# A change to a kernel

A Trainium2 kernel in raw Bass. Each change is traced through the code before it is run; then its result is given, and at the end why.

## The inputs

From the reference program:

~~~python
kernel_name = 'mk_seq_preln_d1_jaxref_r8_4e3b61'
~~~

The reference program's inputs, by name, type and shape:

~~~text
L0_attn_in_seq: float32 [16, 256, 128]
L0_attn_t_k: float32 [128, 128]
L0_attn_t_v: float32 [128, 128]
L0_attn_t_q: float32 [128, 128]
L0_attn_W1: float32 [32, 128]
L0_attn_b1: float32 [32]
L0_attn_W2: float32 [128, 32]
L0_attn_b2: float32 [128]
L0_ffn_attn_norm_w: float32 [128]
L0_ffn_ffn_norm_w: float32 [128]
L0_ffn_qkv_w: float32 [128, 1536]
L0_ffn_qkv_b: float32 [1536]
L0_ffn_proj_w: float32 [1024, 128]
L0_ffn_proj_b: float32 [128]
L0_ffn_attn_sink: float32 [16]
L0_ffn_gate_w: float32 [128, 32]
L0_ffn_gate_b: float32 [32]
L0_ffn_W_up: float32 [32, 128, 256]
L0_ffn_W_down: float32 [32, 128, 128]
~~~

## The kernel

This version passes the check below. Parts that the changes do not touch are left out, as marked.

~~~python
from contextlib import ExitStack
import concourse.bass as bass
import concourse.mybir as mybir
F32 = mybir.dt.float32
BF16 = mybir.dt.bfloat16
I32 = mybir.dt.int32
U32 = mybir.dt.uint32
ALU = mybir.AluOpType
ACT = mybir.ActivationFunctionType
AX = mybir.AxisListType
P = 128
SEQS, TOK, D = 16, 256, 128
TPS = TOK // P
TILES = SEQS * TPS
# ... lines 15 to 17 left out
HEADS, KV, DH = 16, 4, 64
# ... lines 19 to 25 left out
EXPERTS, TOPK, DFF = 32, 4, 128
# ... lines 27 to 33 left out
GROUP = 4
# ... lines 35 to 42 left out
def tiles(ap):
    return ap.rearrange("p (t d) -> p t d", t=TPS)
# ... lines 45 to 47 left out
def after(eng, sem, value):
    if not isinstance(value, int) or value > 0:
        eng.wait_ge(sem, value)
# ... lines 51 to 62 left out
def with_sink(cols):
    return slice(cols.start, cols.stop + 1)
# ... lines 65 to 68 left out
def send_pick(m, par, c):
    m["nc"].gpsimd.indirect_dma_start(
        m["xs"], bass.IndirectOffsetOnAxis(ap=m["slot"][:, par, c:c + 1], axis=0),
        m["h2"][:, par, c // TOPK, :], None).then_inc(m["sent"][par], 16)
def program(nc, a, out):
    with ExitStack() as ctx:
        def sb(name, shape, dt=F32):
            return ctx.enter_context(nc.sbuf_tensor(name, shape, dt))
        m = {"nc": nc, "a": a, "out": out}
        m["x"] = sb("x_all", [P, TILES, D])
        m["ident"] = sb("ident_sb", [P, P])
        m["before"] = sb("before_bf", [P, P], BF16)
        m["ones_bf"] = sb("ones_bf", [P, P], BF16)
        m["rope"] = sb("rope_sb", [P, TPS, 2, HALF])
        m["neghalf"] = sb("neghalf", [P, TILES])
        m["wqkv"] = sb("wqkv_sb", [P, QKV])
        m["wproj"] = sb("wproj_sb", [P, PAIRS, D])
        m["norms"] = sb("norms_sb", [P, 2])
        m["gate"] = sb("gate_sb", [P, EXPERTS])
# ... lines 88 to 94 left out
        m["pick_row"] = sb("pick_row", [P, TILES, TOPK])
# ... lines 96 to 122 left out
def loads(m):
    a, x = m["a"], m["x"]
    signals = {
# ... lines 126 to 136 left out
        "small_loaded": [
            (m["mask_f"][:], a["mask"]), (m["before_f"][:], a["before"]),
            (m["bias_f"][:], a["bias"].rearrange("(p c) -> p c", p=NB_ROWS)),
# ... lines 140 to 143 left out
        "attn_loaded": [
            (m["norms"][:], a["norms"]),
# ... lines 146 to 148 left out
            (m["gate"][:], a["gate"])],
# ... lines 150 to 178 left out
            nc.gpsimd.memset(m["ones"][:], 1.0)
            nc.gpsimd.memset(m["masksum"][:], 0.0)
            nc.gpsimd.memset(m["upto"][:], 1.0)
def layers(m):
    nc, x, ident = m["nc"], m["x"], m["ident"]
    fast, fast2, b1 = m["fast"], m["fast2"], m["b1"]
    with ExitStack() as ctx:
        def sb(name, shape, dt=F32):
            return ctx.enter_context(nc.sbuf_tensor("l_" + name, shape, dt))
        def ps(name):
# ... lines 189 to 194 stand in the diff
        h, r, rT = sb("h", [P, TPS, P]), sb("r", [P, TPS, D]), sb("rT", [P, TOK])
        a_tok, expo, tanh, num, den, inv, cdf, apdf = (
            sb(n, [P, TPS, HID]) for n in "a_tok expo tanh num den inv cdf apdf".split())
        da = sb("da", [P, TPS, P])
        filler = sb("filler", [P, 512], BF16)
# ... lines 200 to 206 stand in the diff
        qT = sb("qT", [P, 2, PAIRS, TOK])
        kpad = sb("kpad", [P, 2, 2, 2, TOK])
        vv = sb("vv", [P, 2, TPS, KV * DH])
        nm, sums, rec = (sb(n, [P, 2, 4]) for n in "nm sums rec".split())
        masked = sb("masked", [P, UNITS, ROW])
        prob, probT = sb("prob", [P, 2, ROW]), sb("probT", [P, 2, 512])
        yT = sb("yT", [P, 2, PAIRS, TOK])
        xx, x2 = (sb(n, [P, TPS, D]) for n in "xx x2".split())
        ss, h2T = sb("ss", [P, TPS]), sb("h2T", [P, TOK])
        glog, top, idx = sb("glog", [P, TPS, EXPERTS]), sb("top", [P, TPS, 8]), sb("idx", [P, TPS, 8], U32)
# ... lines 217 to 223 left out
        side_q, side_f, side_g = ps("side_q"), ps("side_f"), ps("side_g")
        names = (
            "filled cleared part constants bias_in ready stat0 rs0 xn xT_ps xT z_ps zT a_ps aT az_ps a_tok z expo gelu tanh slope apdf sloped "
            "rT_ps rT hr_ps h r dh_ps da g_ps w out_ps x1 "
            "stat small norms hn hn_ps hT qkv_ps cos sin added qk_ps qk_out v_out "
            "s_ps nm exped rec normed t_ps probT y_ps yT "
            "proj_ps xx x2 ss rms2 h2 h2_ps h2T gate_ps glog top w_in wexp wrec idx idxf hot picked rank_ps "
# ... lines 231 to 233 left out
        def live(k):
            return 0 <= k < SEQS
# ... lines 236 to 240 left out
        def tile_of(q, t):
            return bass.ds(q * TPS + t, 1)
# ... lines 243 to 250 left out
        def _(sp):
# ... lines 252 to 262 left out
            for e0 in range(0, EXPERTS, 8):
                rows = nc.values_load_multi_w_load_instructions(
                    m["pad_i"][0:1, e0:e0 + 8], engines=[sp.engine], min_val=0, max_val=ROWS - PAD_ROWS)[1]
                for r in rows:
                    sp.dma_start(m["xs"][bass.ds(r, PAD_ROWS), :].rearrange("(p k) d -> p k d", p=P),
                                 m["zeros"][:]).then_inc(m["padded"], 16)
        @block.tensor
        def _(pe):
            mm, tr = nc.tensor.matmul, nc.tensor.transpose
            def bias(dst, c0, c1):
                mm(dst, m["ones_bf"][:], m["bias3"][:, c0:c1], start=True, stop=False)
            def scores(n, par, u):
# ... lines 275 to 284 left out
                after(pe, s["nm"], done - 3)
# ... lines 286 to 293 left out
            def turn_probs(n, par, u):
# ... lines 295 to 297 left out
                after(pe, s["yT"], done - 2)
# ... lines 299 to 310 left out
                    for hh in range(2):
                        g = 2 * g2 + hh
                        blk = 2 * hh + k if second else 2 * k + hh
                        dst = turned[u % 2][hh * DH:(hh + 1) * DH, 0:P] if second else \
                            turned[u % 2][hh * DH:(hh + 1) * DH, k * P:(k + 1) * P]
                        ins = mm(dst, vv[:, ap, k if second else 0, g * DH:(g + 1) * DH],
                                 probT[:, u % 2, blk * P:(blk + 1) * P],
                                 start=(k == 0 or not second), stop=(k == 1 or not second))
                ins.then_inc(s["y_ps"], 1)
            def x_turn(n, par):
                F = n
                if not live(F):
                    return
                after(pe, s["hT"], n - 1)
                pe.wait_ge(s["xn"], F * TPS + TPS)
                for t in range(TPS):
                    ins = tr(side_f[:, t * P:(t + 1) * P], xn[:, t, :], ident[:])
                ins.then_inc(s["xT_ps"], 1)
            def z_products(n, par):
                F, O = n, n - 1
                if not (live(F) or live(O)):
                    return
                if live(F):
                    pe.wait_ge(s["xT"], F + 1)
                    ins = mm(side_f[:, 0:TOK], m["tkT"][:], xnT[:, par, :], start=True, stop=True)
                else:
                    pe.wait_ge(s["hT"], O)
                if live(O):
                    ins = mm(side_f[:, TOK:], m["tqT"][:], xnT[:, 1 - par, :], start=True, stop=True)
                ins.then_inc(s["z_ps"], 1)
            def a_products(n, par):
# ... lines 342 to 345 left out
                after(pe, s["w"], 3 * n)
                if live(F):
                    ins = mm(side_f[:, 0:TOK], fast[:, 0, :], zT[:, 0, :], start=True, stop=True)
                if live(O):
                    ins = mm(side_f[:, TOK:], fast[:, 0, :], zT[:, 1, :], start=True, stop=True)
                ins.then_inc(s["a_ps"], 1)
            def z_rows(n, par):
# ... lines 353 to 356 left out
                for t in range(TPS):
                    mm(side_f[:, TOK + t * P:TOK + (t + 1) * P], xnT[:, par, t * P:(t + 1) * P], m["tkT"][:],
                       start=True, stop=True)
                for t in range(TPS):
                    ins = tr(side_f[:, t * P:(t + 1) * P], aT[:, 0, t * P:(t + 1) * P], ident[:])
                ins.then_inc(s["az_ps"], 1)
            def residual_cols(n, par):
# ... lines 364 to 368 left out
                mm(side_f[:, 0:TOK], dkvT[:], xnT[:, par, :], start=True, stop=False)
                pe.wait_ge(s["gelu"], n + 1)
                mm(side_f[:, 0:TOK], fast2[:], hT2[:, 0, :], start=False, stop=True).then_inc(s["rT_ps"], 1)
            def residual_rows(n, par):
# ... lines 373 to 376 left out
                for t in range(TPS):
                    dst, tok = side_f[:, TOK + t * P:TOK + (t + 1) * P], slice(t * P, (t + 1) * P)
                    mm(dst, xnT[:, par, tok], dkvT[:], start=True, stop=False)
                    mm(dst, hT2[:, 0, tok], fast2[:], start=False, stop=True)
                for t in range(TPS):
                    ins = tr(side_f[:, t * P:(t + 1) * P], hT2[:, 0, t * P:(t + 1) * P], ident[:])
                ins.then_inc(s["hr_ps"], 1)
            def hidden_grad(n, par):
# ... lines 385 to 389 left out
                for t in range(TPS):
                    ins = mm(side_f[:, t * HID:(t + 1) * HID], rT[:, t * P:(t + 1) * P], fast[:, 1, 0:HID],
                             start=True, stop=True)
                ins.then_inc(s["dh_ps"], 1)
            def output(n, par):
# ... lines 395 to 397 left out
                after(pe, s["da"], n + 1 if live(n) else 0)
                if not live(n):
                    pe.wait_ge(s["gelu"], n + 1)
                for t in range(TPS):
                    dst, tok = side_f[:, t * P:(t + 1) * P], slice(t * P, (t + 1) * P)
# ... lines 403 to 405 left out
            def gradients(n, par):
# ... lines 407 to 412 left out
                for t in range(TPS):
                    mm(side_f[:, HID:2 * HID], r[:, t, :], h[:, t, 0:HID], start=(t == 0), stop=(t == TPS - 1))
                for t in range(TPS):
                    mm(side_f[:, P:2 * P], h[:, t, :], r[:, t, :], start=(t == 0), stop=(t == TPS - 1))
                for t in range(TPS):
                    mm(side_f[:, 0:HID], z[:, t, :], da[:, t, 0:HID], start=(t == 0), stop=(t == TPS - 1))
                for t in range(TPS):
                    ins = mm(side_f[:, 2 * P:2 * P + 1], da[:, t, :], h[:, t, HID:HID + 1],
                             start=(t == 0), stop=(t == TPS - 1))
                ins.then_inc(s["g_ps"], 1)
            def norm_turn(n, par):
# ... lines 424 to 430 left out
                pe.wait_ge(s["hn"], O * TPS + TPS)
                for t in range(TPS):
                    ins = tr(side_f[:, t * P:(t + 1) * P], hn[:, t, :], ident[:])
                ins.then_inc(s["hn_ps"], 1)
            def qkv(n, par, c):
# ... lines 436 to 446 left out
                after(pe, s["qk_out"], N * CHUNKS + c - (1 if n == 2 else 0))
                bias(dst[:], part * 512, (part + 1) * 512)
# ... lines 449 to 460 left out
            def project(t, k):
                def stage(n, par):
# ... lines 463 to 465 left out
                    cols = slice(t * P, (t + 1) * P)
                    if t == 1 and k == 0:
                        after(pe, s["place"], B)
                    pe.wait_ge(s["yT"], B * UNITS + UNITS - t * (3 - 2 * k))
                    if k == 0:
                        bias(side_g[:, cols], QKV, QKV + D)
                    for p in range(4 * k, 4 * k + 4):
                        ins = mm(side_g[:, cols], yT[:, par, p, cols], m["wproj"][:, p, :], start=False,
# ... lines 474 to 484 left out
            def gate(n, par):
# ... lines 486 to 489 left out
                for t in range(TPS):
                    cols = slice(t * EXPERTS, (t + 1) * EXPERTS)
                    bias(side_g[:, cols], QKV + D, QKV + D + EXPERTS)
                    ins = mm(side_g[:, cols], h2T[:, t * P:(t + 1) * P], m["gate"][:], start=False, stop=True)
                ins.then_inc(s["gate_ps"], 1)
            def ranks(n, par):
# ... lines 496 to 499 left out
                for t in range(TPS):
                    cols = slice(t * EXPERTS, (t + 1) * EXPERTS)
                    mm(side_g[:, cols], m["ones_bf"][:], m["masksum"][:], start=True, stop=False)
                    if t == 1:
                        mm(side_g[:, cols], m["ones_bf"][:], picked[:, 0, :], start=False, stop=False)
                    ins = mm(side_g[:, cols], m["before"][:], picked[:, t, :], start=False, stop=True)
                if B == PAD_SEQ:
                    cols = slice(TPS * EXPERTS, (TPS + 1) * EXPERTS)
                    mm(side_g[:, cols], m["ones_bf"][:], m["masksum"][:], start=True, stop=False)
                    mm(side_g[:, cols], m["ones_bf"][:], picked[:, 0, :], start=False, stop=False)
                    ins = mm(side_g[:, cols], m["ones_bf"][:], picked[:, 1, :], start=False, stop=True)
                ins.then_inc(s["rank_ps"], 1)
            side = {0: [x_turn, project(1, 0)], 1: [z_products, project(1, 1)], 2: [a_products, project(0, 0)],
                    3: [z_rows, project(0, 1)], 5: [residual_cols], 6: [residual_rows, h2_turn],
                    7: [hidden_grad, gate], 8: [output], 9: [ranks], 10: [gradients], 11: [norm_turn]}
            def keep_clock(count, bank):
                for _ in range(count):
                    mm(bank[:], m["ones_bf"][:], filler[:], start=True, stop=True)
            def iteration(n, par):
                for u in range(UNITS):
                    scores(n, par, u + 2)
                    if n == 2 and u == 0:
                        qkv(n, par, 0)
                    if n == 2 and u % 2 == 0 and u < UNITS - 2:
                        qkv(n, par, u // 2 + 1)
                    elif n != 2 and u % 2 == 0:
                        qkv(n, par, u // 2)
                    if u > 5 and u % 2 == 1:
                        values(n, par, u - 1)
                    for stage in side.get(u, []):
# ... lines 530 to 544 left out
        def _(v):
            V = nc.vector
            def quotients(n, par, u):
# ... lines 548 to 550 left out
                cols = unit(u)[2]
                b, w = u % 2, cols.stop - cols.start
# ... lines 553 to 555 left out
                for j in range(w):
                    ins = V.tensor_scalar(prob[:, b, head_cols(u, j)], prob[:, b, head_cols(u, j)],
                                          rec[:, b, j:j + 1], None, ALU.mult)
                ins.then_inc(s["normed"], 1)
            def minima(n, par, u):
                A, ap, u, done = at_unit(n, par, u)
                if not live(A):
                    return
                cols = unit(u)[2]
                b, w = u % 2, cols.stop - cols.start
                keys = 512 // w
                v.wait_ge(s["s_ps"], done)
                for j in range(w):
                    ins = V.tensor_tensor_reduce(
                        out=masked[:, u, head_cols(u, j)], in0=score[u % 3][:, j * keys:(j + 1) * keys],
                        in1=m["mask_f"][:, 2 * P - keys:2 * P], scale=-0.125,
# ... lines 572 to 587 stand in the diff
                    return
                lo, hi = (0 if live(F) else TOK), (512 if live(O) else TOK)
                v.wait_ge(s["a_ps"], n + 1)
                V.tensor_scalar(aT[:].rearrange("p a t -> p (a t)")[:, lo:hi], side_f[:, lo:hi], b1[:], TINY,
                                ALU.add, ALU.add).then_inc(s["aT"], 1)
            def a_rows(n, par):
                F = n
                if not live(F):
# ... lines 596 to 602 stand in the diff
                V.reciprocal(inv[:], a_tok[:]).then_inc(s["slope"], 1)
            def slope_pdf(n, par):
                F = n
                if not live(F):
                    return
                v.wait_ge(s["tanh"], F + 1)
                V.tensor_scalar(den[:], tanh[:], 1.0, None, ALU.add).then_inc(s["slope"], 1)
                V.tensor_scalar(num[:], tanh[:], -INV_SQRT_2PI, INV_SQRT_2PI, ALU.mult, ALU.add) \
                    .then_inc(s["slope"], 1)
                v.wait_ge(s["slope"], 6 * F + 2)
                V.reciprocal(den[:], den[:]).then_inc(s["slope"], 1)
                v.wait_ge(s["slope"], 6 * F + 3)
                V.tensor_tensor(num[:], num[:], a_tok[:], ALU.mult).then_inc(s["slope"], 1)
                v.wait_ge(s["slope"], 6 * F + 5)
                V.tensor_tensor(apdf[:], num[:], den[:], ALU.mult).then_inc(s["apdf"], 1)
            def slope_cdf(n, par):
                F = n
                if not live(F):
# ... lines 621 to 627 stand in the diff
                v.wait_ge(s["slope"], 6 * F + 6)
                V.tensor_tensor(cdf[:], cdf[:], apdf[:], ALU.add).then_inc(s["sloped"], 1)
            def hidden_grad(n, par):
                F = n
                if not live(F):
                    return
                v.wait_ge(s["sloped"], F + 1)
                v.wait_ge(s["dh_ps"], F + 1)
                V.tensor_tensor(da[:, :, 0:HID], tiles(side_f[:, 0:TPS * HID]), cdf[:], ALU.mult).then_inc(s["da"], 1)
            def output(n, par):
                O = n - 1
                if not live(O):
                    return
                v.wait_ge(s["out_ps"], O + 1)
                xt = x[:, bass.ds(O * TPS, TPS), :]
                V.tensor_tensor(xt, tiles(side_f[:, 0:TOK]), xt, ALU.add).then_inc(s["x1"], 1)
                v.wait_ge(s["x1"], O + 1)
                for t in range(TPS):
                    V.bn_stats(stats[:, t, :], x[:, tile_of(O, t), :].squeeze(1)).then_inc(s["stat"], 1)
# ... lines 647 to 660 stand in the diff
                    return
                v.wait_ge(s["g_ps"], F + 1)
                V.scalar_tensor_tensor(out=fast[:, :, 0:HID], in0=side_f[:, 0:2 * HID].rearrange("p (a k) -> p a k", a=2),
                                       scalar=GRAD_SCALE, in1=fast[:, :, 0:HID],
                                       op0=ALU.mult, op1=ALU.add).then_inc(s["w"], 1)
                V.scalar_tensor_tensor(out=fast2[:], in0=side_f[:, P:2 * P], scalar=GRAD_SCALE,
                                       in1=fast2[:], op0=ALU.mult, op1=ALU.add).then_inc(s["w"], 1)
                V.scalar_tensor_tensor(out=b1[:], in0=side_f[:, 2 * P:2 * P + 1], scalar=GRAD_SCALE,
                                       in1=b1[:], op0=ALU.mult, op1=ALU.add).then_inc(s["w"], 1)
            def rope(n, par, c):
# ... lines 671 to 674 left out
                if n == 2 and c == 0:
                    v.wait_ge(m["attn_loaded"], ATTN_LOADS * 16)
                v.wait_ge(s["qkv_ps"], N * CHUNKS + c + 1)
                after(v, s["qk_ps"], N * CHUNKS + c - 1)
                src = chunk_bank(n, c)[:, 0:heads * DH].rearrange("p (h a f) -> p h a f", h=heads, a=2)
                cos = m["rope"][:, t, 0, :][:, None, None, :].broadcast_to([P, heads, 2, HALF])
                sin = m["rope"][:, t, 1, :][:, None, :].broadcast_to([P, heads, HALF])
                dc = t_cos[:, c % 2, 0:heads * DH].rearrange("p (h a f) -> p h a f", h=heads, a=2)
                dn = t_sin[:, c % 2, 0:heads * DH].rearrange("p (h a f) -> p h a f", h=heads, a=2)
                V.tensor_tensor(dc, src, cos, ALU.mult).then_inc(s["cos"], 1)
# ... lines 685 to 697 stand in the diff
                    return
                v.wait_ge(s["xx"], TPS * B + TPS)
                after(v, s["x_sum"], B)
                v.wait_ge(s["proj_ps"], 4 * B + 4)
                V.tensor_tensor(x2[:], tiles(side_g[:, 0:TOK]), xx[:], ALU.add).then_inc(s["x2"], 1)
                v.wait_ge(s["x2"], B + 1)
                for t in range(TPS):
                    V.tensor_tensor_reduce(out=prod[:, t].rearrange("p k e -> p (k e)"), in0=x2[:, t, :], in1=x2[:, t, :], scale=1.0,
                                           scalar=0.0, op0=ALU.mult, op1=ALU.add,
                                           accum_out=ss[:, t:t + 1]).then_inc(s["ss"], 1)
            def h2_rows(n, par):
# ... lines 709 to 711 left out
                after(v, sent[par], (B - par) * (TPS * TOPK * 8))
                v.wait_ge(s["rms2"], 2 * B + 2)
                for t in range(TPS):
                    V.tensor_scalar(h2[:, par, t, 0:D], x2[:, t, :], ss[:, t:t + 1], None, ALU.mult).then_inc(s["h2"], 1)
                V.tensor_copy(h2[:, par, :, D + TOPK:D + 2 * TOPK], m["pick_row"][:, bass.ds(B * TPS, TPS), :])
            def pick(n, par):
# ... lines 718 to 727 left out
                V.tensor_scalar(ntop[:], top[:, :, 0], -1.0, None, ALU.mult).then_inc(s["w_in"], 1)
                for t in range(TPS):
                    V.max_index(idx[:, t, :], top[:, t, :], glog[:, t, :]).then_inc(s["idx"], 1)
            def one_hot(n, par):
# ... lines 732 to 746 left out
            def places(n, par):
# ... lines 748 to 759 left out
            def slots(n, par):
                B = n - 4
                if not live(B):
                    return
                v.wait_ge(s["prod"], B + 1)
                slotf = h2[:, par, :, D:D + TOPK]
                V.tensor_reduce(slotf, prod[:], AX.X, ALU.add).then_inc(s["slotf"], 1)
                v.wait_ge(s["wrec"], B + 1)
                V.tensor_tensor(h2[:, par, :, D + 2 * TOPK:WIDE], wexp[:],
                                wrec[:, :, None].broadcast_to([P, TPS, TOPK]), ALU.mult)
# ... lines 770 to 784 stand in the diff
                    if n == 0 and 3 <= u < 11:
                        if u == 3:
                            v.wait_ge(m["x_loaded"], X_LOADS * 16)
                        input_stats(4 * u - 10, min(4 * u - 6, TILES))
                    if n == 0 and u == 4:
                        constants()
                    for stage in side.get(u, []):
                        stage(n, par)
            def input_stats(first, last):
                for t in range(first, last):
                    V.bn_stats(stats0[:, t, :], x[:, t, :]).then_inc(s["stat0"], 1)
                v.wait_ge(s["stat0"], first + last)
                for t in range(first, last):
                    V.bn_aggr(mv0[:, t, :], stats0[:, t, :]).then_inc(s["stat0"], 1)
            def constants():
                v.wait_ge(m["small_loaded"], SMALL_LOADS * 16)
                src = m["bias_f"]
                for k in range(3):
                    V.tensor_copy(part[:, k, :], src[:]).then_inc(s["part"], 1)
                    if k < 2:
                        v.wait_ge(s["part"], 2 * k + 1)
                        V.tensor_tensor(rest[:, k, :], src[:], part[:, k, :], ALU.subtract).then_inc(s["part"], 1)
                        v.wait_ge(s["part"], 2 * k + 2)
                        src = rest[:, k, :]
                V.tensor_copy(m["before"][:], m["before_f"][:])
                V.tensor_scalar(m["base_e"][:], m["iota_e"][:], float(REGION), None, ALU.mult)
                V.tensor_scalar(m["negsink"][:], m["negsink"][:], -1.0, None, ALU.mult).then_inc(s["constants"], 1)
                v.wait_ge(s["constants"], 1)
                for u in range(UNITS):
                    cols = unit(u)[2]
                    w = cols.stop - cols.start
                    rows = masked[:, u, 0:w * (512 // w + SINK)].rearrange("p (j k) -> p j k", j=w)
                    V.tensor_copy(rows[:, :, 512 // w], m["negsink"][:, cols])
            V.memset(h[:], 0.0)
            V.memset(da[:], 0.0)
            V.memset(hT2[:], 0.0).then_inc(s["cleared"], 1)
            v.wait_ge(s["cleared"], 1)
            V.memset(hT2[HID:HID + 1, :, :], 1.0).then_inc(s["ready"], 1)
            v.wait_ge(m["first_loaded"], FIRST_LOADS * 16)
# ... lines 824 to 831 stand in the diff
            A_ = nc.scalar
            def exps(n, par, u):
                A, ap, u, done = at_unit(n, par, u)
                if not live(A):
                    return
                _, second, cols = unit(u)
                b, w = u % 2, cols.stop - cols.start
                act.wait_ge(s["nm"], done)
                after(act, s["t_ps"], done - 2)
                for j in range(w):
                    cols = with_sink(head_cols(u, j))
                    ins = A_.activation(prob[:, b, cols], masked[:, u, cols], ACT.Exp, bias=nm[:, b, j:j + 1],
                                        scale=-1.0, accum_out=sums[:, b, j:j + 1])
                ins.then_inc(s["exped"], 1)
            def take_probs(n, par, u):
# ... lines 847 to 850 left out
                after(act, s["y_ps"], done - 2)
                A_.copy(probT[:, u % 2, :], turned[u % 2][:]).then_inc(s["probT"], 1)
            def take_y(n, par, u):
                A, ap, u, done = at_unit(n, par, u)
                if not live(A):
                    return
                pairs, second, _ = unit(u)
                act.wait_ge(s["y_ps"], done)
                if second:
                    A_.copy(yT[:, ap, pairs[0], P:TOK], turned[u % 2][:, 0:P]).then_inc(s["yT"], 1)
# ... lines 861 to 866 stand in the diff
                act.wait_ge(s["xT_ps"], n + 1)
                A_.copy(xnT[:, par, :], side_f[:, 0:TOK]).then_inc(s["xT"], 1)
            def zT_out(n, par):
                F, O = n, n - 1
                if not (live(F) or live(O)):
                    return
                lo, hi = (0 if live(F) else 1), (2 if live(O) else 1)
                act.wait_ge(s["z_ps"], n + 1)
                A_.copy(zT[:, lo:hi, :], side_f[:].rearrange("p (a t) -> p a t", a=2)[:, lo:hi, :]) \
                    .then_inc(s["zT"], 1)
            def gelus(n, par):
# ... lines 878 to 882 left out
                A_.activation(hT2[0:HID, lo:hi, :], aT[0:HID, lo:hi, :], ACT.Gelu).then_inc(s["gelu"], 1)
                if live(F):
                    act.wait_ge(s["expo"], F + 1)
                    A_.activation(tanh[:], expo[:], ACT.Tanh).then_inc(s["tanh"], 1)
            def rT_out(n, par):
# ... lines 888 to 890 left out
                A_.copy(rT[:], side_f[:, 0:TOK]).then_inc(s["rT"], 1)
            def hT_out(n, par):
# ... lines 893 to 897 left out
                after(act, s["qkv_ps"], O * CHUNKS)
                act.wait_ge(s["hn_ps"], O + 1)
                A_.activation(hT[:], side_f[:, 0:TOK], ACT.Copy, scale=m["norms"][:, 0:1]).then_inc(s["hT"], 1)
            def v_out(n, par, c):
# ... lines 902 to 905 left out
                after(act, s["y_ps"], (N - 1) * UNITS)
                A_.copy(vv[:, par, c, :], chunk_bank(n, c)[:, KV * DH:2 * KV * DH]).then_inc(s["v_out"], 1)
            def qk_out(n, par, c):
# ... lines 909 to 914 left out
                if c < 2:
                    for half in range(2):
                        rows = slice(half * DH, (half + 1) * DH)
                        ins = A_.copy(kpad[rows, par, :, half, tok],
                                      chunk_bank(n, c)[rows, 0:2 * P].rearrange("p (g t) -> p g t", g=2))
                else:
                    p0 = 4 * (c // 2 - 1)
                    ins = A_.copy(qT[:, par, p0:p0 + 4, tok], chunk_bank(n, c)[:].rearrange("p (b t) -> p b t", b=4))
                ins.then_inc(s["qk_out"], 1)
            def h2T_out(n, par):
                B = n - 4
                if not live(B):
                    return
                act.wait_ge(s["h2_ps"], B + 1)
                A_.activation(h2T[:], side_g[:, 0:TOK], ACT.Copy, scale=m["norms"][:, 1:2]).then_inc(s["h2T"], 1)
            def weights(n, par):
                B = n - 4
                if not live(B):
                    return
                act.wait_ge(s["w_in"], B + 1)
# ... lines 935 to 941 stand in the diff
                    take_y(n, par, u - 2)
                    exps(n, par, u + 1)
                    if u in (0, 2):
                        v_out(n, par, u // 2)
                    if u % 2 == 1:
# ... lines 947 to 952 stand in the diff
            g = nc.gpsimd
            def rope_add(n, par, c):
                N = n - 2
                if not live(N):
                    return
                w = (4 if c < 2 else 8) * DH
                pool.wait_ge(s["sin"], 2 * (N * CHUNKS + c) + 2)
                g.tensor_tensor(t_cos[:, c % 2, 0:w], t_cos[:, c % 2, 0:w], t_sin[:, c % 2, 0:w], ALU.add).then_inc(s["added"], 1)
            def norms(n, par):
                O = n - 1
                if not live(O):
# ... lines 964 to 983 stand in the diff
                    return
                pool.wait_ge(s["ss"], B * 2 + 2)
                g.tensor_scalar(ss[:], ss[:], 1.0 / D, EPS, ALU.mult, ALU.add).then_inc(s["rms2"], 1)
                pool.wait_ge(s["rms2"], 2 * B + 1)
                g.tensor_tensor(ss[:], ss[:], m["neghalf"][:, 0:TPS], ALU.pow).then_inc(s["rms2"], 1)
                xt = x[:, bass.ds(B * TPS, TPS), :]
                g.tensor_tensor(xt, xt, x2[:], ALU.add).then_inc(s["x_sum"], 1)
            def spread(n, par):
                B = n - 4
# ... lines 993 to 995 left out
                g.tensor_tensor(prod[:], hot[:], place[:, :, None, :].broadcast_to([P, TPS, TOPK, EXPERTS]),
                                ALU.mult).then_inc(s["prod"], 1)
                for t in range(TPS):
                    after(pool, s["masksum"], TPS * B + t)
# ... lines 1000 to 1012 left out
            side = {4: [rms2], 9: [norms], 10: [spread]}
            def iteration(n, par):
                for u in range(UNITS):
                    if u % 2 == 0:
                        rope_add(n, par, u // 2)
                    if u < (TPS * TOPK // 2 if n < SEQS + 3 else 2):
                        send(n, par, u)
                    for stage in side.get(u, []):
                        stage(n, par)
                    if n == SEQS + 3 and u == 4:
                        send(n, par, 2)
                        send(n, par, 3)
            g.memset(filler[:], 0.0).then_inc(s["filled"], 1)
            g.memset(kpad[:], 0.0).then_inc(s["ready"], 1)
            def input_scales(k, first, last):
# ... lines 1028 to 1035 stand in the diff
                            pattern=[[1, EXPERTS], [-1, EXPERTS]], channel_multiplier=0)
            input_scales(1, TPS, 6)
            input_scales(2, 6, TILES)
            run(iteration)
def experts(m):
    nc, ident, x = m["nc"], m["ident"], m["x"]
    XT, FOUND, YO = 6, 8, 4
    BUFS, LOADS = 4, 2
    N = TILES // LOADS
    with ExitStack() as ctx:
        def sb(name, shape, dt=F32):
            return ctx.enter_context(nc.sbuf_tensor("e_" + name, shape, dt))
# ... lines 1048 to 1053 left out
        sq = sb("sq", [P, EXPERTS, EXPERTS])
# ... lines 1055 to 1063 left out
        eq, pick = sb("eq", [P, GROUP, TOPK]), sb("pick", [P, GROUP, 2, TOPK])
# ... lines 1065 to 1071 left out
        s = {n: sem(n) for n in
             "cnt_ps step placed rows_ps planned xT_ps xT up_ps act hid hidT_ps hidT y_ps y eq pick mine dest "
# ... lines 1074 to 1079 left out
        def live(g):
            return 0 <= g < GROUPS
# ... lines 1082 to 1085 left out
        def _(sp):
            sp.wait_ge(s["placed"], 1)
            def load(g):
# ... lines 1089 to 1094 left out
                if g >= XT:
                    sp.wait_ge(s["xT_ps"], g - XT + 1)
                    sp.wait_ge(s["pick"], g - XT + 1)
                for j in range(GROUP):
                    sp.dma_start(xt[:, g % XT, j, :], m["xs"][bass.ds(first[j], P), :]).then_inc(arrived[g % XT], 16)
# ... lines 1100 to 1111 left out
        def _(pool):
# ... lines 1113 to 1115 left out
            for g in range(GROUPS):
                for j in range(GROUP):
                    pool.wait_ge(s["y"], g * GROUP + j + 1)
                    g_.indirect_dma_start(m["ys"], bass.IndirectOffsetOnAxis(ap=dest[:, g % FOUND, j:j + 1], axis=0),
                                          yo[:, g % YO, j, :], None).then_inc(sent[g % YO], 16)
        @block.vector
        def _(v):
# ... lines 1123 to 1132 left out
            step(V.tensor_tensor(sq[:], m["upto"][:], ntile[:, None, :].broadcast_to([P, EXPERTS, EXPERTS]), ALU.mult))
            step(V.tensor_reduce(cum[:], sq[:], AX.X, ALU.add))
# ... lines 1135 to 1138 left out
            step(V.tensor_tensor(cost[:], past[:], ntile[:, None, :].broadcast_to(wide), ALU.mult))
            step(V.tensor_reduce(skip_t[:], cost[:], AX.X, ALU.add))
            step(V.tensor_tensor(skip_t[:], m["tile_id"][:], skip_t[:], ALU.subtract))
            step(V.scalar_tensor_tensor(out=skip_t[:], in0=exp_t[:], scalar=float(REGION // P), in1=skip_t[:],
                                        op0=ALU.mult, op1=ALU.add))
            V.tensor_scalar(exp_t[:], exp_t[:], float(EXPERTS - 1), None, ALU.min)
            for c in range(COLS):
                ins = V.tensor_scalar(diag[:, c, :], ident[:], skip_t[:, c:c + 1], None, ALU.mult)
            ins.then_inc(s["planned"], 1)
            v.wait_ge(s["rows_ps"], 1)
            V.tensor_scalar(row_i[:], p_x[0:1, 0:COLS * P], float(P), None, ALU.mult).then_inc(s["placed"], 1)
            V.tensor_copy(codes[:], p_y[0:1, 0:COLS * P // GROUP]).then_inc(s["placed"], 1)
            V.tensor_scalar(own[:], p_x[:, 0:COLS * P], float(P), m["tile_id"][:, 0:1], ALU.mult, ALU.add) \
# ... lines 1152 to 1161 left out
            def find_products(g):
# ... lines 1163 to 1166 left out
                V.tensor_tensor(pick[:], info[:, :, 1:3, :], eq[:, :, None, :].broadcast_to([P, GROUP, 2, TOPK]),
                                ALU.mult).then_inc(s["pick"], 1)
            def find_sums(g):
# ... lines 1170 to 1172 left out
                v.wait_ge(s["pick"], g + 1)
                V.tensor_reduce(mine[:, g % FOUND], pick[:], AX.X, ALU.add).then_inc(s["mine"], 1)
# ... lines 1175 to 1180 left out
            def hidden_turned(g):
# ... lines 1182 to 1184 left out
                after(v, s["y_ps"], g - 1)
                V.tensor_copy(hidT[:, g % 2], p_h[:].rearrange("p (j t) -> p j t", j=GROUP)).then_inc(s["hidT"], 1)
            def gated(g):
# ... lines 1188 to 1190 left out
                after(v, s["hidT_ps"], g - 1)
                V.tensor_tensor(hid[:, g % 2], act[:, g % 2], p_up[g % 2][:, :, 0:DFF], ALU.mult) \
# ... lines 1193 to 1213 left out
        def _(act_):
            A = nc.scalar
            A.activation(act[:, 0, 0, 0:COLS], m["tile_id"][:], ACT.Silu)
            def take_x(g):
                if not live(g):
                    return
                act_.wait_ge(s["xT_ps"], g + 1)
                after(act_, s["up_ps"], g - 1)
                A.activation(xT[:, g % 2], p_x[:].rearrange("p (j t) -> p j t", j=GROUP), ACT.Copy,
                             scale=m["norms"][:, 1:2]).then_inc(s["xT"], 1)
            def silu(g):
# ... lines 1225 to 1227 left out
                after(act_, s["hid"], g - 1)
                A.activation(act[:, g % 2], p_up[g % 2][:, :, DFF:2 * DFF], ACT.Silu).then_inc(s["act"], 1)
            def take_y(g):
# ... lines 1231 to 1235 left out
                for j in range(GROUP):
                    A.activation(yo[:, g % YO, j, :], p_y[:, j * P:(j + 1) * P], ACT.Copy,
                                 scale=mine[:, g % FOUND, j, 1:2]).then_inc(s["y"], 1)
# ... lines 1239 to 1249 left out
        def _(pe):
# ... lines 1251 to 1271 left out
            def turn_x(g):
# ... lines 1273 to 1275 left out
                after(pe, s["xT"], g)
                for j in range(GROUP):
                    ins = tr(p_x[:, j * P:(j + 1) * P], xt[:, g % XT, j, 0:D], ident[:])
                ins.then_inc(s["xT_ps"], 1)
            def up(g):
# ... lines 1281 to 1283 left out
                after(pe, s["hid"], g - 1)
                for j in range(GROUP):
                    ins = mm(p_up[g % 2][:, j, :], xT[:, g % 2, j, :],
                             m["wup"][:, bass.ds(expert(g, j) * (2 * DFF), 2 * DFF)], start=True, stop=True)
                ins.then_inc(s["up_ps"], 1)
            def turn_hidden(g):
# ... lines 1290 to 1292 left out
                after(pe, s["hidT"], g)
# ... lines 1294 to 1296 left out
            def down(g):
# ... lines 1298 to 1300 left out
                after(pe, s["y"], g * GROUP)
                for j in range(GROUP):
                    ins = mm(p_y[:, j * P:(j + 1) * P], hidT[:, g % 2, j, :],
                             m["wdown"][:, bass.ds(expert(g, j) * D, D)], start=True, stop=True)
# ... lines 1305 to 1311 left out
def _layout(v):
# ... lines 1313 to 1316 left out
    cols = np.concatenate([h * DH + split for h in heads] + [(HEADS + g_) * DH + split for g_ in range(KV)]
# ... lines 1318 to 1325 left out
    return {
# ... lines 1327 to 1330 left out
        "norms": np.stack([g["L0_ffn_attn_norm_w"], g["L0_ffn_ffn_norm_w"]], 1),
        "wqkv": g["L0_ffn_qkv_w"][:, cols], "wproj": g["L0_ffn_proj_w"][rows],
        "bias": np.concatenate([g["L0_ffn_qkv_b"][cols], g["L0_ffn_proj_b"], g["L0_ffn_gate_b"]]),
        "sink": sink.reshape(-1),
        "gate": g["L0_ffn_gate_w"], "wup": g["L0_ffn_W_up"], "wdown": g["L0_ffn_W_down"],
# ... lines 1336 to 1357 left out
~~~

## The check

Each version is built for the chip and then run in the instruction-level simulator with its race detector on. The run must end, and the outputs must be finite and agree with the reference within bounds. A version can fail by a data race, a semaphore race, a deadlock, NaN or inf, wrong values, a read of memory that it has not written, or a refusal by the build. The simulator fills memory that was never written with NaN and refuses most reads of bytes that still belong to an earlier tile.

## Change 1, to the kernel above

~~~diff
--- before.py
+++ after.py
@@ -189,6 +189,7 @@
             return ctx.enter_context(nc.psum_tensor("l_" + name, [P, 512], F32))
         dkvT = sb("dkvT", [P, P])
         stats0, mv0, rstd0 = sb("stats0", [P, TILES, 6]), sb("mv0", [P, TILES, 2]), sb("rstd0", [P, TILES])
+        shift0 = sb("shift0", [P, TILES])
         xn, xnT = sb("xn", [P, TPS, D]), sb("xnT", [P, 2, TOK])
         zT, z = sb("zT", [P, 2, TOK]), sb("z", [P, TPS, D])
         aT, hT2 = sb("aT", [P, 2, TOK]), sb("hT2", [P, 2, TOK])
@@ -200,7 +201,8 @@
         part = sb("part", [NB_ROWS, 3, NB // NB_ROWS], BF16)
         rest = sb("rest", [NB_ROWS, 2, NB // NB_ROWS])
         stats, mv = sb("stats", [P, TPS, 6]), sb("mv", [P, TPS, 2])
-        mean_all, rs_all = sb("mean_all", [P, TILES]), sb("rs_all", [P, TILES])
+        shift_all, rs_all = sb("shift_all", [P, TILES]), sb("rs_all", [P, TILES])
+        nmean, shift = sb("nmean", [P, TPS]), sb("shift", [P, TPS])
         rs, sq, rms = sb("rs", [P, TPS]), sb("sq", [P, TPS]), sb("rms", [P, TPS])
         hn, hT = sb("hn", [P, TPS, D]), sb("hT", [P, TOK])
         t_cos, t_sin = sb("t_cos", [P, 2, 512]), sb("t_sin", [P, 2, 512])
@@ -572,16 +574,6 @@
                         scalar=m["negsink"][:, cols.start + j:cols.start + j + 1],
                         op0=ALU.add, op1=ALU.min, accum_out=nm[:, b, j:j + 1])
                 ins.then_inc(s["nm"], 1)
-            def x_norm(n, par):
-                F = n + 1
-                if not live(F):
-                    return
-                if n in (0, 1):
-                    v.wait_ge(s["rs0"], 2 * n + 4)
-                after(v, s["xT_ps"], F)
-                for t in range(TPS):
-                    V.tensor_scalar(xn[:, t, :], x[:, tile_of(F, t), :].squeeze(1), mv0[:, tile_of(F, t), 0],
-                                    rstd0[:, tile_of(F, t)], ALU.subtract, ALU.mult).then_inc(s["xn"], 1)
             def a_bias(n, par):
                 F, O = n, n - 1
                 if not (live(F) or live(O)):
@@ -596,7 +588,6 @@
                     return
                 v.wait_ge(s["az_ps"], F + 1)
                 V.tensor_copy(a_tok[:], tiles(side_f[:, 0:TOK])[:, :, 0:HID]).then_inc(s["a_tok"], 1)
-                V.tensor_copy(z[:], tiles(side_f[:, TOK:2 * TOK])).then_inc(s["z"], 1)
                 v.wait_ge(s["a_tok"], F + 1)
                 V.scalar_tensor_tensor(out=expo[:], in0=a_tok[:], scalar=0.25, in1=a_tok[:],
                                        op0=ALU.mult, op1=ALU.mult).then_inc(s["expo"], 1)
@@ -621,7 +612,6 @@
                     return
                 v.wait_ge(s["hr_ps"], F + 1)
                 V.tensor_copy(h[:, :, 0:HID + 1], tiles(side_f[:, 0:TOK])[:, :, 0:HID + 1]).then_inc(s["h"], 1)
-                V.tensor_copy(r[:], tiles(side_f[:, TOK:2 * TOK])).then_inc(s["r"], 1)
                 v.wait_ge(s["h"], F + 1)
                 V.tensor_tensor(cdf[:], inv[:], h[:, :, 0:HID], ALU.mult).then_inc(s["slope"], 1)
                 v.wait_ge(s["apdf"], F + 1)
@@ -647,14 +637,6 @@
                 v.wait_ge(s["stat"], 4 * O + 2)
                 for t in range(TPS):
                     V.bn_aggr(mv[:, t, :], stats[:, t, :]).then_inc(s["stat"], 1)
-            def normed_rows(n, par):
-                O = n - 1
-                if not live(O):
-                    return
-                v.wait_ge(s["norms"], O + 1)
-                for t in range(TPS):
-                    V.tensor_scalar(hn[:, t, :], x[:, tile_of(O, t), :].squeeze(1), mv[:, t, 0:1], rms[:, t:t + 1],
-                                    ALU.subtract, ALU.mult).then_inc(s["hn"], 1)
             def update(n, par):
                 F = n
                 if not live(F):
@@ -685,13 +667,6 @@
                 V.scalar_tensor_tensor(out=dn[:, :, 0, :], in0=src[:, :, 1, :], scalar=-1.0, in1=sin,
                                        op0=ALU.mult, op1=ALU.mult).then_inc(s["sin"], 1)
                 V.tensor_tensor(dn[:, :, 1, :], src[:, :, 0, :], sin, ALU.mult).then_inc(s["sin"], 1)
-            def centred(n, par):
-                B = n - 4
-                if not live(B):
-                    return
-                for t in range(TPS):
-                    V.tensor_scalar(xx[:, t, :], x[:, tile_of(B, t), :].squeeze(1), mean_all[:, tile_of(B, t)],
-                                    rs_all[:, tile_of(B, t)], ALU.subtract, ALU.mult).then_inc(s["xx"], 1)
             def attended(n, par):
                 B = n - 4
                 if not live(B):
@@ -770,15 +745,12 @@
                 v.wait_ge(s["slotf"], B + 1)
                 V.tensor_copy(slot[:, par].rearrange("p (t k) -> p t k", t=TPS), slotf).then_inc(s["slot"], 1)
             side = {2: [a_bias], 3: [a_rows], 4: [attended], 5: [slope_pdf, h2_rows], 6: [slope_cdf],
-                    7: [pick, hidden_grad], 8: [one_hot], 9: [output], 10: [normed_rows, places],
-                    11: [x_norm, slots]}
+                    7: [pick, hidden_grad], 8: [one_hot], 9: [output], 10: [places], 11: [slots]}
             def iteration(n, par):
                 for u in range(UNITS):
                     if u == 11:
                         update(n, par)
                     quotients(n, par, u)
-                    if u == 3:
-                        centred(n, par)
                     minima(n, par, u + 2)
                     if u % 2 == 0:
                         rope(n, par, u // 2)
@@ -824,8 +796,6 @@
             v.wait_ge(m["fast_loaded"], FAST_LOADS * 16)
             V.tensor_tensor(dkvT[:], m["tkT"][:], m["tvT"][:], ALU.subtract).then_inc(s["ready"], 1)
             input_stats(0, TPS)
-            v.wait_ge(s["rs0"], 2)
-            x_norm(-1, 1)
             run(iteration)
         @block.scalar
         def _(act):
@@ -861,6 +831,46 @@
                 else:
                     A_.copy(yT[:, ap, pairs[0]:pairs[0] + 2, 0:P],
                             turned[u % 2][:, 0:2 * P].rearrange("p (k t) -> p k t", k=2)).then_inc(s["yT"], 1)
+            def x_norm(n, par):
+                F = n + 1
+                if not live(F):
+                    return
+                if n < 2:
+                    act.wait_ge(s["rs0"], 4 * n + 8)
+                after(act, s["xT_ps"], F)
+                for t in range(TPS):
+                    A_.activation(xn[:, t, :], x[:, tile_of(F, t), :].squeeze(1), ACT.Identity,
+                                  bias=shift0[:, tile_of(F, t)], scale=rstd0[:, tile_of(F, t)]).then_inc(s["xn"], 1)
+            def normed_rows(n, par):
+                O = n - 1
+                if not live(O):
+                    return
+                act.wait_ge(s["norms"], O + 1)
+                for t in range(TPS):
+                    A_.activation(hn[:, t, :], x[:, tile_of(O, t), :].squeeze(1), ACT.Identity,
+                                  bias=shift[:, t:t + 1], scale=rms[:, t:t + 1]).then_inc(s["hn"], 1)
+            def centred(n, par):
+                B = n - 4
+                if not live(B):
+                    return
+                after(act, s["x2"], B)
+                for t in range(TPS):
+                    A_.activation(xx[:, t, :], x[:, tile_of(B, t), :].squeeze(1), ACT.Identity,
+                                  bias=shift_all[:, tile_of(B, t)], scale=rs_all[:, tile_of(B, t)]) \
+                        .then_inc(s["xx"], 1)
+            def z_out(n, par):
+                F = n
+                if not live(F):
+                    return
+                act.wait_ge(s["az_ps"], F + 1)
+                after(act, s["g_ps"], F)
+                A_.copy(z[:], tiles(side_f[:, TOK:2 * TOK])).then_inc(s["z"], 1)
+            def r_out(n, par):
+                F = n
+                if not live(F):
+                    return
+                act.wait_ge(s["hr_ps"], F + 1)
+                A_.copy(r[:], tiles(side_f[:, TOK:2 * TOK])).then_inc(s["r"], 1)
             def xT_out(n, par):
                 if not live(n):
                     return
@@ -935,7 +945,8 @@
                 for t in range(TPS):
                     A_.activation(wexp[:, t, :], top[:, t, 0:TOPK], ACT.Exp, bias=ntop[:, t:t + 1],
                                   accum_out=wsum[:, t:t + 1]).then_inc(s["wexp"], 1)
-            side = {0: [xT_out], 1: [zT_out], 4: [gelus], 5: [rT_out], 6: [h2T_out], 8: [weights], 11: [hT_out]}
+            side = {0: [xT_out], 1: [zT_out], 3: [centred, z_out], 4: [gelus], 5: [rT_out], 6: [r_out, h2T_out],
+                    8: [weights], 10: [x_norm, normed_rows], 11: [hT_out]}
             def iteration(n, par):
                 for u in range(UNITS):
                     take_probs(n, par, u - 1)
@@ -947,6 +958,7 @@
                         qk_out(n, par, u // 2)
                     for stage in side.get(u, []):
                         stage(n, par)
+            x_norm(-1, 1)
             run(iteration)
         @block.gpsimd
         def _(pool):
@@ -964,20 +976,24 @@
                     return
                 pool.wait_ge(s["stat"], 4 * O + 4)
                 g.tensor_scalar(rs[:], mv[:, :, 1], EPS, None, ALU.add).then_inc(s["small"], 1)
-                g.tensor_copy(mean_all[:, bass.ds(O * TPS, TPS)], mv[:, :, 0])
-                pool.wait_ge(s["small"], O * 6 + 1)
+                g.tensor_scalar(nmean[:], mv[:, :, 0], -1.0, None, ALU.mult).then_inc(s["small"], 1)
+                pool.wait_ge(s["small"], O * 8 + 2)
                 g.tensor_tensor(rs[:], rs[:], m["neghalf"][:, 0:TPS], ALU.pow).then_inc(s["small"], 1)
-                pool.wait_ge(s["small"], O * 6 + 2)
+                pool.wait_ge(s["small"], O * 8 + 3)
                 g.tensor_tensor(sq[:], rs[:], rs[:], ALU.mult).then_inc(s["small"], 1)
                 g.tensor_copy(rs_all[:, bass.ds(O * TPS, TPS)], rs[:])
-                pool.wait_ge(s["small"], O * 6 + 3)
+                g.tensor_tensor(shift_all[:, bass.ds(O * TPS, TPS)], nmean[:], rs[:], ALU.mult)
+                pool.wait_ge(s["small"], O * 8 + 4)
                 g.tensor_tensor(sq[:], sq[:], mv[:, :, 1], ALU.mult).then_inc(s["small"], 1)
-                pool.wait_ge(s["small"], O * 6 + 4)
+                pool.wait_ge(s["small"], O * 8 + 5)
                 g.tensor_scalar(sq[:], sq[:], EPS, None, ALU.add).then_inc(s["small"], 1)
-                pool.wait_ge(s["small"], O * 6 + 5)
+                pool.wait_ge(s["small"], O * 8 + 6)
                 g.tensor_tensor(sq[:], sq[:], m["neghalf"][:, 0:TPS], ALU.pow).then_inc(s["small"], 1)
-                pool.wait_ge(s["small"], O * 6 + 6)
-                g.tensor_tensor(rms[:], sq[:], rs[:], ALU.mult).then_inc(s["norms"], 1)
+                pool.wait_ge(s["small"], O * 8 + 7)
+                after(pool, s["hn"], O * TPS)
+                g.tensor_tensor(rms[:], sq[:], rs[:], ALU.mult).then_inc(s["small"], 1)
+                pool.wait_ge(s["small"], O * 8 + 8)
+                g.tensor_tensor(shift[:], nmean[:], rms[:], ALU.mult).then_inc(s["norms"], 1)
             def rms2(n, par):
                 B = n - 4
                 if not live(B):
@@ -1028,8 +1044,11 @@
                 cols = slice(first, last)
                 pool.wait_ge(s["stat0"], 2 * last)
                 g.tensor_scalar(rstd0[:, cols], mv0[:, cols, 1], EPS, None, ALU.add).then_inc(s["rs0"], 1)
-                pool.wait_ge(s["rs0"], 2 * k + 1)
+                g.tensor_scalar(shift0[:, cols], mv0[:, cols, 0], -1.0, None, ALU.mult).then_inc(s["rs0"], 1)
+                pool.wait_ge(s["rs0"], 4 * k + 2)
                 g.tensor_tensor(rstd0[:, cols], rstd0[:, cols], m["neghalf"][:, cols], ALU.pow).then_inc(s["rs0"], 1)
+                pool.wait_ge(s["rs0"], 4 * k + 3)
+                g.tensor_tensor(shift0[:, cols], shift0[:, cols], rstd0[:, cols], ALU.mult).then_inc(s["rs0"], 1)
             input_scales(0, 0, TPS)
             g.memset(rs[:], 0.0).then_inc(s["ready"], 1)
             g.affine_select(out=m["upto"][:], in_=m["upto"][:], compare_op=ALU.is_ge, fill=0.0, base=0,
~~~

### Trace

1. Diff, hunk by hunk.
- New SBUF `shift0` [P,32].
- `mean_all` becomes `shift_all`; new `nmean`, `shift` [P,2].
- Vector loses `x_norm` (waits `rs0`, `xT_ps`), the `z` and `r` copies, `normed_rows` (wait `norms`), `centred`, and the prologue wait on `rs0`.
- Scalar gains `x_norm`, `normed_rows`, `centred`, `z_out`, `r_out` at u=10, 10, 3, 3, 6, and `x_norm(-1, 1)` before the loop. Two of them read PSUM `side_f`.
- Pool `norms` now has eight `small` increments per O, plus `shift`. `input_scales` has four `rs0` increments per k.

2. `rs0` counts. In `input_scales(k)` the increments are: add EPS (4k+1), negate (4k+2), wait 4k+2, pow (4k+3), wait 4k+3, product (4k+4). Three calls give 12. Scalar waits `4 * n + 8`: 4 at n=-1, 8 at n=0, 12 at n=1. F=0 uses tiles 0-1 (k=0), F=1 uses tiles 2-3 (k=1, which covers 2-5), and from n=1 on all 32 tiles are ready. Every increment comes from Pool. The product reads a finished `rstd0` and a finished negated mean.

3. Are the x tiles loaded before Scalar reads them? Vector waits `first_loaded` or `x_loaded`, then raises `stat0`; Pool waits `2 * last` and raises `rs0`. Scalar inherits the load through that chain. `n < 2` is the same kind of comparison as `n < SEQS + 3`, already used on n.

4. `small` counts for O: add 1, `nmean` 2, wait 8O+2, pow 3, wait, square 4, then the unsignalled `rs_all` and `shift_all`, wait 8O+4, 5, wait, 6, wait, 7, wait 8O+7, `rms` 8, wait 8O+8, `shift` raising `norms`. That is eight per trip, so O=15 ends at 128 and each wait matches. `shift_all` reads `rs` after 8O+3, when the pow is complete, and `nmean` after 8O+2.

5. Can Pool overwrite `rms` or `shift` under Scalar? `after(pool, s["hn"], O * TPS)` precedes both writes, and `hn` rises when Scalar's readers finish. For O=1 the wait is 2, exactly the two activations of O=0. Ordered.

6. Removing the Vector wait on `norms` could expose `mv`: Vector rewrites it in `output(n+1)` while Pool may still be reading it. `output` waits `out_ps` from PE. PE ran `norm_turn` at u=11 of the previous trip, which has `pe.wait_ge(s["hn"], O * TPS + TPS)`, and `hn` follows `norms`, which follows Pool's reads. The order survives through Scalar and PE. The same chain covers `nmean`, which Pool rewrites only after the new `stat`.

7. `xn` reuse: `after(act, s["xT_ps"], F)` waits for the transposes of F-1. At n=0 the wait is 1, already seen by `xT_out`. Does Vector's later write of x[F] meet Scalar's read? `out_ps` for F depends on `xn`, then `x_turn`, `xT` and later products, so it follows the read.

8. `hn` reuse: `hT_out` at u=11 of the previous trip has `act.wait_ge(s["hn_ps"], O + 1)`, raised after PE read `hn`. The new write is a later Scalar instruction, so it is ordered.

9. `centred`: `after(act, s["x2"], B)` protects `xx` from the previous `attended`. Its inputs `rs_all` and `shift_all` for B were written before the `norms` increment that Scalar awaited in `normed_rows` at n=B+1. The two writes carry no increment of their own, but each Q7 core takes its own share in order and the final instruction completes on all cores. Pool's later write of x[B] waits `ss`, which follows `x2` and `xx`. Vector's `attended` already has `v.wait_ge(s["xx"], TPS * B + TPS)`.

10. `z` and `r` reuse: PE `gradients` reads both and raises `g_ps`. `z_out` waits `after(act, s["g_ps"], F)` at u=3, and `r_out` comes later on Scalar, so both are covered. The PE waits on `z`, `r`, `a_tok` and `h` before it rewrites `side_f` lie in left-out lines of `residual_cols` and `hidden_grad`; whether they name both halves cannot be read.

11. PSUM `side_f` is [P,512] F32, 2 KiB, one bank. After `az_ps`, Vector reads columns 0:256 (`a_tok`) and Scalar reads 256:512 (`z_out`), with nothing between them. After `hr_ps` the same holds for `h` and `r_out`. The columns are disjoint and both accesses are reads, so no value depends on their order. The Trainium skill's page on PSUM, however, says two engines on one bank and quadrant collide, reads against reads included. On hardware this pair is a hazard. The check names a bank conflict as a kind of race; whether its detector counts two reads is not shown. This stays open.

12. Deadlock. Scalar at u=10 waits `norms`, from Pool u=9, from `stat` in Vector u=9, from `out_ps` in PE u=8. Vector at u=9 needs `exped` for unit 9 (Scalar u=8) and `s_ps` for unit 11 (PE u=9). None of these needs Scalar past u=9. `z_out` at u=3 needs PE `z_rows`, which follows Vector's `a_bias` at u=2. `r_out` at u=6 follows PE `residual_rows`, after `rT_out` at u=5. At n=0, `rs0` ≥ 8 needs Vector's u=3 statistics, and Pool calls `input_scales(1...)` before its loop. No cycle appears.

13. Operands. Scalar's `Identity` takes [P,1] scale and bias pointers and may read PSUM; the skill's page on ScalarE gives `func(scale * in + bias)` with per-partition pointers. x*rs + (-mean*rs) equals (x-mean)*rs up to fp32 rounding. SBUF growth is under 200 bytes of data per partition.

14. Weighing. Counts, buffer reuse and progress all close on printed lines. The riskiest access is the pair of concurrent reads of `side_f` by Vector and Scalar, with the unseen PE waits beside it. For plain data, disjoint read-only columns close the first. The forecast leans to a pass, with a bank-conflict report as the main alternative.

Verdict before the run: it passes the check (chance of passing: 60 in 100).

### Result

The version failed with a data race.

~~~text
PsumBankConflict: PSUM bank conflict (core 0): DVE READ(l_side_f) and the earlier Activation READ(l_side_f) both use PSUM bank 6, partitions 0-31, and nothing orders them: the earlier instruction is Activation instruction #5 and engine DVE is only synchronized with Activation instructions through #4.
Prior Instruction I-9037 : ACT TensorCopy wait:S[l_az_ps]>=1 out=[dt.float32@l_z_set:[[256, 128], [1, 256]]] in=[dt.float32@l_side_f_set+256:[[512, 128], [1, 256]]]  update:S[l_z]++1
Current Instruction I-5442 : DVE TensorCopy wait:S[l_az_ps]>=1 out=[dt.float32@l_a_tok_set:[[64, 128], [1, 64]]] in=[dt.float32@l_side_f_set:[[512, 128], [128, 2], [1, 32]]]  update:S[l_a_tok]++1
~~~

## Trying a fix

Step 11 found it. The prior ACT TensorCopy, `update:S[l_z]++1`, is `z_out`; the current DVE copy into `l_a_tok` is in `a_rows`. Both wait only for `az_ps` ≥ 1 and read bank 6. `r_out` and the `h` copy repeat this, so each Scalar copy must follow Vector's.

~~~diff
--- before.py
+++ after.py
@@ -865,4 +865,5 @@
                 act.wait_ge(s["az_ps"], F + 1)
                 after(act, s["g_ps"], F)
+                act.wait_ge(s["a_tok"], F + 1)
                 A_.copy(z[:], tiles(side_f[:, TOK:2 * TOK])).then_inc(s["z"], 1)
             def r_out(n, par):
@@ -871,4 +872,5 @@
                     return
                 act.wait_ge(s["hr_ps"], F + 1)
+                act.wait_ge(s["h"], F + 1)
                 A_.copy(r[:], tiles(side_f[:, TOK:2 * TOK])).then_inc(s["r"], 1)
             def xT_out(n, par):
~~~

`a_tok` and `h` rise once per live F, so `F + 1` orders both read pairs. Each Vector copy needs only Scalar work placed before the new wait, so no cycle appears. `z` and `r` again rise last, as in the original kernel, so a left-out PE wait on either likely covers both reads. The remaining risk is a left-out PE wait that names only `a_tok` or `h`, or a second race among the moved stages. Chance of passing: 80 in 100.

The patched version failed with a data race.

~~~text
PsumBankConflict: PSUM bank conflict (core 0): DVE READ(l_side_f) and the earlier PE WRITE(l_side_f) both use PSUM bank 6, partitions 0-31, and nothing orders them: the earlier instruction is PE instruction #48 and engine DVE is only synchronized with PE instructions through #44. Two engines may not access one 2048-byte PSUM bank within the same 32-partition quadrant at the same time, reads included and whether or not their bytes overlap (here partitions 0-127 on PE and 0-127 on DVE): the bank is one single-ported RAM per partition and the hardware does not arbitrate. On trn2 the NEFF runs to completion and NRT reports TRAINIUM_NC_ERROR_TYPE_PSUM_COLLISION (NRT_EXEC_COMPLETED_WITH_ERR, code 1004), a colliding read can return corrupted data and a colliding Activation or DVE write is mostly dropped; measured for every pairing of a PE write, an Activation read or write and a DVE read or write in one block, clean across quadrants and across banks. Order the two with a semaphore wait, or put them on different banks. (neuron-cc's scheduler fences such pairs, in a pass concourse does not ru
~~~

### A second try, on top of the first

The first fault is gone: the `a_tok` and Scalar reads no longer appear, and one it hid now shows. The cut message has Vector reading `side_f` against PE write #48, while Vector knows PE only through #44. It names no stage; likely #44 is the end of `gradients` at n=0, and #48 is the last write of `x_turn` at n=1. `update` waits for `g_ps` and reads the bank at u=11. Formerly Vector's `x_norm` followed it, so `xn` ≥ 4 covered those reads. Scalar now raises `xn` at u=10 without `update`, and `after(pe, s["hT"], n - 1)` waits for nothing at n=1. `a_products` waits for `w` only after both writes. `x_turn` is the first writer, so it needs `w` ≥ 3n; PE order carries that to `z_products`.

~~~diff
--- before.py
+++ after.py
@@ -325,4 +325,5 @@
                     return
                 after(pe, s["hT"], n - 1)
+                after(pe, s["w"], 3 * n)
                 pe.wait_ge(s["xn"], F * TPS + TPS)
                 for t in range(TPS):
~~~

`update` raises `w` three times per live n, so 3n covers every `side_f` read of the previous trip's update before PE writes again. `a_products` already demands the same count at u=2, and Vector's previous u=11 update needs nothing from PE's new trip, so no cycle appears. The stage is inferred from a cut message. Another order that `hn`, `z` or `r` supplied from Vector could still be missing in left-out waits. Chance of passing: 80 in 100.

The patched version passed the check.

The run confirms that the two orders satisfy the check; the extra wait in `x_turn` was not run alone, and the patched version was not run on a chip. The patch cures both faults. Scalar keeps both copies but gives up their overlap with Vector's, and `x_turn` now follows `update`. The forecast of the first try leaned on left-out PE waits. The stages named for #44 and #48, and `update` as the Vector reader, stay an inference. The second try also says that 3n covers the reads of `update` "before PE writes again". That holds at n=1, but in a trip with a live O, `norm_turn` at u=11 writes `side_f` before the next `x_turn`. The new wait comes too late for that write, whose order against `update` rests on left-out lines.

## Why change 1 failed

The message and the Trainium skill's PSUM page give the rule: two engines in one bank and 32-partition quadrant must be ordered, reads of disjoint columns included. Before the change Vector made both copies of each pair, on one queue.

The second fault adds a rule. A semaphore that one engine raises with a compute instruction also covers that engine's earlier compute reads, and this cover is lost when another engine raises it without being ordered after those reads itself.

A chip would go wrong too where the first pair's reads overlap in time (not run): that page measures `PSUM_COLLISION`, status 1004 and wrong data for a ScalarE read overlapping a VectorE read.

The trace in hindsight. The forecast was wrong. Step 11 found the exact pair and the rule, then left it open because "whether its detector counts two reads is not shown". Step 14 dropped it: "disjoint read-only columns close the first". Columns do not separate a bank, and the cited page says that reads against reads collide. Step 11 also says that the check names a bank conflict; the printed check does not name one, and the bank conflict was reported as a data race.

No step visited the cover of Vector's `side_f` reads that was lost when `x_norm` left Vector, and the second run bears this out: a PE write met a Vector read of `side_f`. Step 7 checked the reuse of `xn` and of x, but not which reads of `side_f` the wait on `xn` in `x_turn` had covered. Step 14's claim that buffer reuse closes on printed lines is therefore false for `side_f`. The patched version supplies the missing order with `after(pe, s["w"], 3 * n)`.

To carry over. When one of several PSUM copies moves to another engine, check whether both engines now touch the same 2 KiB bank and quadrant with no order between them, as when both hold only the same wait; disjoint columns and read-only access do not help. For every instruction that moves, check also which earlier reads its semaphore used to cover.
